# A change to a kernel

A Trainium2 kernel in Tile for eight cores. Each change is traced through the code before it is run; then its result is given, and at the end why.

## The inputs

From the reference program:

~~~python
kernel_name = 'mk_prb_d1_jaxref_r4_38bd3c'
_drawn_inputs = setup_float32
def setup_float32(seed: int=0):
    np.random.seed(seed)
    _w = jnp.asarray
    def _L0_attn_setup():
        import jax, jax.numpy as jnp
        import numpy as np
        K_FACTOR = 0.5
        key = jax.random.key(0)
        k1, k2, k3, k4 = jax.random.split(key, 4)
        B, S, H, I = (1, 512, 1024, 2752)
        x = jax.random.normal(k1, (B, S, H), dtype=jnp.float32)
        w_gate = jax.random.normal(k2, (I, H), dtype=jnp.float32) * 0.02
        w_up = jax.random.normal(k3, (I, H), dtype=jnp.float32) * 0.02
        w_down = jax.random.normal(k4, (H, I), dtype=jnp.float32) * 0.02
        return {'x': x, 'w_gate': w_gate, 'w_up': w_up, 'w_down': w_down}
    _L0_attn_in = _L0_attn_setup()
    def _L0_ffn_setup():
        import jax, jax.numpy as jnp
        import numpy as np
        HID, INT, LAT, NE, K = (1024, 2048, 512, 8, 2)
        LN_EPS = 1e-05
        def _layernorm(x, gamma, beta):
            mu = jnp.mean(x, axis=-1, keepdims=True)
            var = jnp.var(x, axis=-1, keepdims=True)
            return (x - mu) * jax.lax.rsqrt(var + LN_EPS) * gamma + beta
        key = jax.random.key(0)
        ks = jax.random.split(key, 8)
        s = lambda d: 1.0 / np.sqrt(d)
        return {'hidden_states': jax.random.normal(ks[0], (4, 512, HID), jnp.float32), 'gate_w': jax.random.normal(ks[1], (HID, NE), jnp.float32) * s(HID), 'up_w': jax.random.normal(ks[2], (HID, INT), jnp.float32) * s(HID), 'down_w': jax.random.normal(ks[3], (INT, HID), jnp.float32) * s(INT), 'fc1_w': jax.random.normal(ks[4], (HID, LAT), jnp.float32) * s(HID), 'fc2_w': jax.random.normal(ks[5], (LAT, HID), jnp.float32) * s(LAT), 'expert_w': jax.random.normal(ks[6], (LAT, LAT), jnp.float32), 'ln_gamma': jnp.ones((HID,), jnp.float32), 'ln_beta': jnp.zeros((HID,), jnp.float32)}
    _L0_ffn_in = _L0_ffn_setup()
    _d = {'L0_attn_x': _L0_attn_in['x'], 'L0_attn_w_gate': _L0_attn_in['w_gate'], 'L0_attn_w_up': _L0_attn_in['w_up'], 'L0_attn_w_down': _L0_attn_in['w_down'], 'L0_ffn_gate_w': _L0_ffn_in['gate_w'], 'L0_ffn_up_w': _L0_ffn_in['up_w'], 'L0_ffn_down_w': _L0_ffn_in['down_w'], 'L0_ffn_fc1_w': _L0_ffn_in['fc1_w'], 'L0_ffn_fc2_w': _L0_ffn_in['fc2_w'], 'L0_ffn_expert_w': _L0_ffn_in['expert_w'], 'L0_ffn_ln_gamma': _L0_ffn_in['ln_gamma'], 'L0_ffn_ln_beta': _L0_ffn_in['ln_beta']}
    _x0 = _d['L0_attn_x']
    _d['L0_attn_x'] = jax.random.normal(jax.random.fold_in(jax.random.key(0), 1), (4, 512, 1024), dtype=_x0.dtype)
    del _x0
    return _d
def setup_float32(seed=0):
    import zlib
    import numpy as np
    out = dict(_drawn_inputs(seed))
    spreads = {'L0_ffn_ln_gamma': (1.0, 0.2), 'L0_ffn_ln_beta': (0.0, 0.1)}
    factors = {}
    for name, (base, spread) in spreads.items():
        noise = np.random.default_rng([zlib.crc32(name.encode()), seed]).standard_normal(out[name].shape)
        drawn = base * np.exp(spread * noise) if base else spread * noise
        out[name] = jnp.asarray(drawn.astype(out[name].dtype))
    for name, factor in factors.items():
        out[name] = (out[name] * factor).astype(out[name].dtype)
    return out
def setup_inputs():
    return {k: jnp.asarray(v).astype(jnp.bfloat16) for k, v in setup_float32(0).items()}
~~~

## The kernel

This version passes the check below.

~~~python
from concourse import mybir
import concourse.bass as bass
from concourse.libnrt import PhysicalAddress, get_dma_mask_from_physical, logical_to_physical_core_id
AF = mybir.ActivationFunctionType
ALU = mybir.AluOpType
BF = mybir.dt.bfloat16
F32 = mybir.dt.float32
I16 = mybir.dt.int16
KB = 1024
I_DIM = 2752
NCH = 22
KEEP0 = 1376
FIRST, SECOND = 1, 0
PARTS = ((FIRST, 0, 512), (FIRST, 512, 512), (SECOND, 0, 512), (SECOND, 512, 256), (SECOND, 768, 256))
NCHUNKS = [(0, 512), (512, 512), (1024, 512), (1536, 512), (2048, 512), (2560, 192)]
GP = [(0, 512), (512, 512), (1024, 1024), (2048, 704)]
UP = [(0, 1024), (1024, 1024), (2048, 704)]
GROUPS = [list(range(8))]
def input_shard_spec():
    a8 = ("core_a", "core_b", "hbm")
    return {
        "L0_attn_x": (("core_a", "core_b"), "hbm", None),
        "L0_attn_w_gate": (None, a8),
        "L0_attn_w_up": (None, a8),
        "L0_attn_w_down": (a8, None),
    }
def kernel(tc, ins, outs):
    nc = tc.nc
    x_d = ins["L0_attn_x"][0, :, :].rearrange("(t p) h -> p t h", p=128)
    with tc.sbuf_pool(name="arena", bufs=1) as ar, tc.sbuf_pool(name="small", bufs=1) as sm, tc.psum_pool(
        name="mm", bufs=6
    ) as pm, tc.psum_pool(name="tr", bufs=2) as pt, tc.manual_schedule():
        gT = ar.tile([128, 8, I_DIM], BF, name="gT", offset=0)
        dT = ar.tile([128, 8, NCH, 128], BF, name="dT", offset=0)
        uT = ar.tile([128, 8, I_DIM], BF, name="uT", offset=44 * KB)
        fin = ar.tile([128, 2, 8, 1024], BF, name="fin", offset=44 * KB)
        y = ar.tile([128, 2, 1024], F32, name="y", offset=76 * KB)
        xb = ar.tile([128, 2, 1024], BF, name="xb", offset=84 * KB)
        upw = ar.tile([128, 8, 2048], BF, name="upw", offset=88 * KB)
        dnw = ar.tile([128, 16, 1024], BF, name="dnw", offset=88 * KB)
        fc1 = ar.tile([128, 8, 512], BF, name="fc1", offset=120 * KB)
        exw = ar.tile([128, 4, 512], BF, name="exw", offset=128 * KB)
        fc2 = ar.tile([128, 4, 1024], BF, name="fc2", offset=132 * KB)
        gam = ar.tile([128, 1024], BF, name="gam", offset=120 * KB)
        bet = ar.tile([128, 1024], BF, name="bet", offset=122 * KB)
        x2 = ar.tile([128, 2, 1024], BF, name="x2", offset=124 * KB)
        S0 = 140 * KB
        W5 = 5632
        s_t = [ar.tile([128, I_DIM], BF, name="s%d" % t, offset=S0 + t * W5) for t in range(2)]
        ab = [ar.tile([128, I_DIM], BF, name="ab%d" % t, offset=S0 + (2 + t) * W5) for t in range(2)]
        su = [ar.tile([128, I_DIM], BF, name="su%d" % t, offset=S0 + (4 + t) * W5) for t in range(2)]
        pT = [ar.tile([128, NCH, 128], BF, name="pT%d" % t, offset=S0 + t * W5) for t in range(2)]
        junk = [ar.tile([128, I_DIM], BF, name="junk%d" % t, offset=S0 + (6 + t) * W5) for t in range(2)]
        g_T = ar.tile([128, I_DIM], BF, name="g_T", offset=S0 + 7 * W5)
        u_T = ar.tile([128, I_DIM], BF, name="u_T", offset=S0 + 4 * W5)
        d_T = ar.tile([128, NCH, 128], BF, name="d_T", offset=S0 + 8 * W5)
        R0 = S0 + 9 * W5
        xT = ar.tile([128, 8, 256], BF, name="xT", offset=R0)
        hT = ar.tile([128, 16, 256], BF, name="hT", offset=R0 + 4 * KB)
        xl = ar.tile([128, 4, 256], BF, name="xl", offset=R0 + 12 * KB)
        eo = ar.tile([128, 4, 256], BF, name="eo", offset=R0 + 14 * KB)
        x1 = ar.tile([128, 2, 1024], BF, name="x1", offset=S0 + 2 * W5)
        xn = ar.tile([128, 2, 1024], BF, name="xn", offset=S0 + 3 * W5)
        rl = ar.tile([128, 2, 512], BF, name="rl", offset=S0 + 1 * W5)
        idn = sm.tile([128, 128], BF, name="idn")
        gw = sm.tile([128, 8, 8], BF, name="gw")
        st = sm.tile([128, 2, 2, 6], F32, name="st")
        mv = sm.tile([128, 2, 2], F32, name="mv")
        rstd = sm.tile([128, 2], F32, name="rstd")
        eps = sm.tile([128, 1], F32, name="eps")
        mhalf = sm.tile([128, 1], F32, name="mhalf")
        lg = sm.tile([128, 2, 8], F32, name="lg")
        t8 = sm.tile([128, 2, 8], F32, name="t8")
        rw = sm.tile([128, 2], F32, name="rw")
        cand = sm.tile([128, 1], F32, name="cand")
        cnt = sm.tile([128, 1], F32, name="cnt")
        okb = sm.tile([128, 1], F32, name="okb")
        nb = sm.tile([128, 1], F32, name="nb")
        asum = sm.tile([128, 1], F32, name="asum")
        q = sm.tile([128, 1], F32, name="q")
        thr = [sm.tile([128, 1], F32, name="thr%d" % t) for t in range(2)]
        upw_d = ins["L0_ffn_up_w"][:, :].rearrange("(c p) f -> p c f", p=128)
        def upw_load(i):
            nc.sync.dma_start(out=upw[:, :, 512 * i : 512 * i + 512], in_=upw_d[:, :, 512 * i : 512 * i + 512])
        for t in range(2):
            nc.sync.dma_start(out=x1[:, t, :], in_=x_d[:, t, :])
        upw_load(0)
        nc.sync.dma_start_transpose(out=g_T[:, None, :], in_=ins["L0_attn_w_gate"][:, :])
        upw_load(1)
        nc.sync.dma_start_transpose(out=u_T[:, None, :], in_=ins["L0_attn_w_up"][:, :])
        upw_load(2)
        upw_load(3)
        def mm_tile():
            return pm.tile([128, 512], F32, name="mmp")
        def tr_tile():
            return pt.tile([128, 8, 128], BF, name="trp")
        nc.gpsimd.memset(idn[:], 0.0)
        nc.gpsimd.affine_select(
            out=idn[:], in_=idn[:], pattern=[[-1, 128]], compare_op=ALU.not_equal, fill=1.0, base=0, channel_multiplier=1
        )
        nc.gpsimd.memset(eps[:], 1e-5)
        nc.gpsimd.memset(mhalf[:], -0.5)
        nc.vector.memset(cand[:], 16384.0)
        nc.vector.memset(nb[:], 0.5 - 16384.0)
        def ln_stats(src, t):
            for c in range(2):
                nc.vector.bn_stats(out=st[:, t, c, :], in_=src[:, t, 512 * c : 512 * c + 512])
            nc.vector.bn_aggr(out=mv[:, t, :], in_=st[:, t, :, :])
            nc.gpsimd.tensor_tensor(out=rstd[:, t : t + 1], in0=mv[:, t, 1:2], in1=eps[:], op=ALU.add)
            nc.gpsimd.tensor_tensor(out=rstd[:, t : t + 1], in0=rstd[:, t : t + 1], in1=mhalf[:], op=ALU.pow)
        def ln_norm(dst, src, t):
            nc.vector.tensor_scalar(
                out=dst[:, t, :],
                in0=src[:, t, :],
                scalar1=mv[:, t, 0:1],
                scalar2=rstd[:, t : t + 1],
                op0=ALU.subtract,
                op1=ALU.mult,
            )
        warm = mm_tile()
        for i in range(7):
            nc.tensor.matmul(warm[:], lhsT=x1[:, 0, 0:128], rhs=x1[:, 0, 0:512], start=(i == 0), stop=(i == 6))
        ln_stats(x1, 0)
        ln_stats(x1, 1)
        for t in range(2):
            ln_norm(xn, x1, t)
            tp = tr_tile()
            for c in range(8):
                nc.tensor.transpose(tp[:, c, :], xn[:, t, 128 * c : 128 * c + 128], idn[:])
            ev = nc.scalar.copy if t == 0 else nc.vector.tensor_copy
            ev(out=xT[:, :, 128 * t : 128 * t + 128], in_=tp[:])
        def gcast(cc, k, dst, src, o, n):
            inc = cc.remote_dma_broadcast_einops(
                dst[:, :, o : o + n], src[:, o : o + n], remote_sem=cc.sems[k], repeat="R p f -> S p R f"
            )
            cc.wait_inc(cc.sems[k], inc, acquire=[dst[:, :, o : o + n]])
        with tc.collective(replica_groups=GROUPS, shared_outs=[gT[:], uT[:]], sems=7) as cc:
            for i, (o, n) in enumerate(GP):
                gcast(cc, i, gT, g_T, o, n)
            for i, (o, n) in enumerate(UP):
                gcast(cc, 4 + i, uT, u_T, o, n)
        for j in range(8):
            ps = mm_tile()
            for b in range(2):
                i = 2 * j + b
                for c in range(8):
                    nc.tensor.matmul(
                        ps[:, 256 * b : 256 * b + 256],
                        lhsT=upw[:, c, 128 * i : 128 * i + 128],
                        rhs=xT[:, c, :],
                        start=(c == 0),
                        stop=(c == 7),
                    )
            nc.scalar.activation(out=rl[:, j % 2, :], in_=ps[:], func=AF.Relu)
            nc.vector.tensor_tensor(
                out=hT[:, 2 * j : 2 * j + 2, :].rearrange("p a b -> p (a b)"), in0=ps[:], in1=rl[:, j % 2, :], op=ALU.mult
            )
        def proj(t, w, o, n):
            ps = mm_tile()
            for c in range(8):
                nc.tensor.matmul(
                    ps[:, 0:n],
                    lhsT=xT[:, c, 128 * t : 128 * t + 128],
                    rhs=w[:, c, o : o + n],
                    start=(c == 0),
                    stop=(c == 7),
                )
            return ps
        def gate(t, k):
            o, n = NCHUNKS[k]
            ps = proj(t, gT, o, n)
            a = nc.scalar.activation(out=s_t[t][:, o : o + n], in_=ps[:, 0:n], func=AF.Silu)
            nc.vector.tensor_scalar(
                out=ab[t][:, o : o + n].bitcast(I16),
                in0=s_t[t][:, o : o + n].bitcast(I16),
                scalar1=0x7FFF,
                scalar2=None,
                op0=ALU.bitwise_and,
            )
            return a
        def d_search(t):
            bit = 16384
            while bit >= 1:
                nc.vector.tensor_scalar(
                    out=junk[0][:].bitcast(I16),
                    in0=ab[t][:].bitcast(I16),
                    scalar1=cand[:],
                    scalar2=None,
                    op0=ALU.is_lt,
                    op1=ALU.add,
                    accum_out=cnt[:],
                )
                nc.vector.tensor_scalar(
                    out=okb[:], in0=cnt[:], scalar1=float(KEEP0), scalar2=float(bit), op0=ALU.is_le, op1=ALU.mult
                )
                last = bit == 1
                nc.vector.scalar_tensor_tensor(
                    out=thr[t][:] if last else cand[:],
                    in0=okb[:],
                    scalar=-1.0 if last else -bit / 2.0,
                    in1=cand[:],
                    op0=ALU.add,
                    op1=ALU.add,
                )
                bit //= 2
                yield
        def a_search(t):
            bit = 16384
            while bit >= 1:
                nc.scalar.activation(
                    out=junk[1][:], in_=ab[t][:].bitcast(I16), func=AF.Sign, bias=nb[:], scale=1.0, accum_out=asum[:]
                )
                nc.scalar.activation(out=q[:], in_=asum[:], func=AF.Sign, bias=1.0, scale=1.0)
                if bit > 1:
                    nc.scalar.activation(out=nb[:], in_=q[:], func=AF.Identity, bias=nb[:], scale=-bit / 2.0)
                bit //= 2
                yield
        ds, as_ = d_search(FIRST), a_search(SECOND)
        def dstep(n=1):
            for _ in range(n):
                next(ds, None)
        def astep(n=1):
            for _ in range(n):
                next(as_, None)
        for k in range(2):
            gate(SECOND, k)
            gate(FIRST, k)
        for k in range(2, 6):
            gate(SECOND, k)
        astep()
        gate(FIRST, 2)
        astep()
        gate(FIRST, 3)
        silu = gate(FIRST, 4)
        astep()
        gate(FIRST, 5)
        def late(load):
            tc.add_manual_dep(
                load.ins,
                silu.ins.name,
                mybir.DependencyInfo(mybir.DependencyClass.Sync, mybir.DependencyReason.DATA),
                reason="load after the gate exchange",
            )
        dnw_d = ins["L0_ffn_down_w"][:, :].rearrange("(c p) f -> p c f", p=128)
        late(nc.sync.dma_start_transpose(out=d_T[:, 0:21, :], in_=ins["L0_attn_w_down"][:, 0:2688]))
        late(nc.sync.dma_start_transpose(out=d_T[:, 21:22, :], in_=ins["L0_attn_w_down"][:, 2624:2752]))
        late(nc.sync.dma_start(out=gw[:], in_=ins["L0_ffn_gate_w"][:, :].rearrange("(c p) f -> p c f", p=128)))
        late(nc.sync.dma_start(out=fc1[:], in_=ins["L0_ffn_fc1_w"][:, :].rearrange("(c p) f -> p c f", p=128)))
        for i in range(4):
            late(nc.sync.dma_start(out=dnw[:, 4 * i : 4 * i + 4, :], in_=dnw_d[:, 4 * i : 4 * i + 4, :]))
        late(nc.sync.dma_start(out=exw[:], in_=ins["L0_ffn_expert_w"][:, :].rearrange("(c p) f -> p c f", p=128)))
        late(nc.sync.dma_start(out=fc2[:], in_=ins["L0_ffn_fc2_w"][:, :].rearrange("(c p) f -> p c f", p=128)))
        with tc.collective(replica_groups=GROUPS, shared_outs=[dT[:]], sems=2) as cc:
            for i in range(2):
                inc = cc.remote_dma_broadcast_einops(
                    dT[:, :, 11 * i : 11 * i + 11, :].rearrange("p r c f -> p r (c f)"),
                    d_T[:, 11 * i : 11 * i + 11, :].rearrange("p c f -> p (c f)"),
                    remote_sem=cc.sems[i],
                    repeat="R p f -> S p R f",
                )
                cc.wait_inc(cc.sems[i], inc, acquire=[dT[:, :, 11 * i : 11 * i + 11, :]])
        for k, (o, n) in enumerate(NCHUNKS):
            for t in (FIRST, SECOND):
                ps = proj(t, uT, o, n)
                nc.vector.tensor_tensor(out=su[t][:, o : o + n], in0=ps[:, 0:n], in1=s_t[t][:, o : o + n], op=ALU.mult)
            dstep()
            astep()
        def latent(src, w, dst, kk, j):
            ps = mm_tile()
            for b in range(2):
                m = 2 * j + b
                for c in range(kk):
                    nc.tensor.matmul(
                        ps[:, 256 * b : 256 * b + 256],
                        lhsT=w[:, c, 128 * m : 128 * m + 128],
                        rhs=src[:, c, :],
                        start=(c == 0),
                        stop=(c == kk - 1),
                    )
            nc.scalar.copy(out=dst[:, 2 * j : 2 * j + 2, :].rearrange("p a b -> p (a b)"), in_=ps[:])
        astep()
        latent(xT, fc1, xl, 8, 0)
        latent(xT, fc1, xl, 8, 1)
        lps = mm_tile()
        for t in range(2):
            for c in range(8):
                nc.tensor.matmul(
                    lps[:, 8 * t : 8 * t + 8],
                    lhsT=xT[:, c, 128 * t : 128 * t + 128],
                    rhs=gw[:, c, :],
                    start=(c == 0),
                    stop=(c == 7),
                )
        dstep(3)
        nc.vector.tensor_copy(out=lg[:].rearrange("p a b -> p (a b)"), in_=lps[:, 0:16])
        for t in range(2):
            nc.vector.max(out=t8[:, t, :], in_=lg[:, t, :])
            nc.vector.tensor_tensor(out=rw[:, t : t + 1], in0=t8[:, t, 0:1], in1=t8[:, t, 1:2], op=ALU.add)
        def ffn_down(pss, t, c0, c1):
            for c in range(c0, c1):
                for hh in range(2):
                    nc.tensor.matmul(
                        pss[hh][:],
                        lhsT=hT[:, c, 128 * t : 128 * t + 128],
                        rhs=dnw[:, c, 512 * hh : 512 * hh + 512],
                        start=(c == 0),
                        stop=(c == 15),
                    )
        def shared_out(pss, t):
            for hh in range(2):
                nc.scalar.copy(out=y[:, t, 512 * hh : 512 * hh + 512], in_=pss[hh][:])
        def routed(t):
            for hh in range(2):
                ps = mm_tile()
                for c in range(4):
                    nc.tensor.matmul(
                        ps[:],
                        lhsT=eo[:, c, 128 * t : 128 * t + 128],
                        rhs=fc2[:, c, 512 * hh : 512 * hh + 512],
                        start=(c == 0),
                        stop=(c == 3),
                    )
                sl = slice(512 * hh, 512 * hh + 512)
                nc.vector.scalar_tensor_tensor(
                    out=y[:, t, sl], in0=ps[:], scalar=rw[:, t : t + 1], in1=y[:, t, sl], op0=ALU.mult, op1=ALU.add
                )
        def mask(t):
            for lo in (0, 1024, 2048):
                hi = min(lo + 1024, I_DIM)
                nc.vector.scalar_tensor_tensor(
                    out=su[t][:, lo:hi],
                    in0=ab[t][:, lo:hi].bitcast(I16),
                    scalar=thr[t][:],
                    in1=su[t][:, lo:hi],
                    op0=ALU.is_ge,
                    op1=ALU.mult,
                )
        def ln_out(t):
            ln_stats(y, t)
            ln_norm(y, y, t)
            nc.gpsimd.tensor_tensor(out=y[:, t, :], in0=y[:, t, :], in1=gam[:], op=ALU.mult)
            nc.gpsimd.tensor_tensor(out=y[:, t, :], in0=y[:, t, :], in1=xb[:, t, :], op=ALU.add)
        def p_transpose(t):
            for g, (c0, n) in enumerate(((0, 8), (8, 8), (16, 6))):
                tp = tr_tile()
                for c in range(c0, c0 + n):
                    col = 128 * c if c < 21 else I_DIM - 128
                    nc.tensor.transpose(tp[:, c - c0, :], su[t][:, col : col + 128], idn[:])
                nc.scalar.copy(out=pT[t][:, c0 : c0 + n, :], in_=tp[:, 0:n, :])
        astep(3)
        sh1 = [mm_tile() for hh in range(2)]
        ffn_down(sh1, FIRST, 0, 16)
        shared_out(sh1, FIRST)
        latent(xl, exw, eo, 4, 0)
        latent(xl, exw, eo, 4, 1)
        dstep(15)
        sh2 = [mm_tile() for hh in range(2)]
        ffn_down(sh2, SECOND, 0, 8)
        routed(FIRST)
        ffn_down(sh2, SECOND, 8, 16)
        astep(15)
        nc.vector.scalar_tensor_tensor(
            out=thr[SECOND][:], in0=q[:], scalar=0.5, in1=nb[:], op0=ALU.mult, op1=ALU.subtract
        )
        shared_out(sh2, SECOND)
        nc.sync.dma_start(out=gam[:], in_=ins["L0_ffn_ln_gamma"][:].partition_broadcast(128))
        nc.sync.dma_start(out=bet[:], in_=ins["L0_ffn_ln_beta"][:].partition_broadcast(128))
        nc.sync.dma_start(out=x2[:], in_=x_d)
        o_d = outs[0].rearrange("a b h -> (a b) h").rearrange("(r t p) h -> p t r h", t=2, p=128)
        with tc.collective(replica_groups=GROUPS, shared_outs=[fin[:]], sems=5) as cc:
            for t in range(2):
                nc.gpsimd.tensor_tensor(out=xb[:, t, :], in0=bet[:], in1=x2[:, t, :], op=ALU.add)
            mask(FIRST)
            p_transpose(FIRST)
            ln_out(FIRST)
            mask(SECOND)
            routed(SECOND)
            ln_out(SECOND)
            for i, (t, lo, n) in enumerate(PARTS):
                if i == 1:
                    p_transpose(SECOND)
                ps = mm_tile()
                for c in range(NCH):
                    r0 = 0 if c < 21 else 64
                    nc.tensor.matmul(
                        ps[:, 0:n],
                        lhsT=pT[t][r0:128, c, :],
                        rhs=dT[r0:128, lo // 128 : (lo + n) // 128, c, :],
                        start=(c == 0),
                        stop=(c == NCH - 1),
                    )
                sl = slice(lo, lo + n)
                nc.vector.tensor_tensor(out=fin[:, t, 0, sl], in0=ps[:, 0:n], in1=y[:, t, sl], op=ALU.add)
            for arm in tc.SwitchCoreId([mybir.EngineType.Pool, mybir.EngineType.SP], n=512):
                rank = arm.logical % 8
                first = arm.logical - rank
                phys = [logical_to_physical_core_id(first + r, arm.node_id_4, trn_type="TRN2") for r in range(8)]
                masks = [get_dma_mask_from_physical(p, phys[0]) for p in phys]
                if rank == 0:
                    cc.wait_entry_barrier(synchronizes=[fin[:, :, 1:8, :]])
                for i, (t, lo, n) in enumerate(PARTS):
                    sl = slice(lo, lo + n)
                    if rank == 0:
                        cc.wait_inc(
                            cc.sems[i], sum(m.bit_count() for m in masks[1:]), acquire=[fin[:, t, 1:8, sl]]
                        )
                        nc.sync.dma_start(out=o_d[:, t, :, sl], in_=fin[:, t, :, sl])
                    else:
                        to = PhysicalAddress.from_phys(phys[0])
                        cc.remote_dma(
                            fin[:, t, rank, sl],
                            fin[:, t, 0, sl],
                            remote_sem=cc.sems[i],
                            pid=to.pnc,
                            routing_id=to.rid,
                            dma_engine_mask=masks[rank],
                        )
~~~

## The check

Each version is built for the chip and then run in the instruction-level simulator with its race detector on. The run must end, and the outputs must be finite and agree with the reference within bounds. A version can fail by a data race, a semaphore race, a deadlock, NaN or inf, wrong values, a read of memory that it has not written, or a refusal by the build. The simulator fills memory that was never written with NaN and refuses most reads of bytes that still belong to an earlier tile. Tile gives a tile its slot at its first write; tiles of one tag take their slots in the order in which the code first writes them, while other ready work may be reordered; a deadlock over slots is found when the kernel is built.

## Change 1, to the kernel above

~~~diff
--- before.py
+++ after.py
@@ -39,20 +39,20 @@
         upw = ar.tile([128, 8, 2048], BF, name="upw", offset=88 * KB)
         dnw = ar.tile([128, 16, 1024], BF, name="dnw", offset=88 * KB)
         fc1 = ar.tile([128, 8, 512], BF, name="fc1", offset=120 * KB)
-        exw = ar.tile([128, 4, 512], BF, name="exw", offset=128 * KB)
-        fc2 = ar.tile([128, 4, 1024], BF, name="fc2", offset=132 * KB)
+        exw = ar.tile([128, 4, 512], BF, name="exw", offset=44 * KB)
+        fc2 = ar.tile([128, 4, 1024], BF, name="fc2", offset=48 * KB)
+        sT = ar.tile([128, 2, NCH, 128], BF, name="sT", offset=128 * KB)
         gam = ar.tile([128, 1024], BF, name="gam", offset=120 * KB)
         bet = ar.tile([128, 1024], BF, name="bet", offset=122 * KB)
         x2 = ar.tile([128, 2, 1024], BF, name="x2", offset=124 * KB)
         S0 = 140 * KB
         W5 = 5632
-        s_t = [ar.tile([128, I_DIM], BF, name="s%d" % t, offset=S0 + t * W5) for t in range(2)]
+        s_t = [ar.tile([128, NCH * 128], BF, name="s%d" % t, offset=S0 + t * W5) for t in range(2)]
         ab = [ar.tile([128, I_DIM], BF, name="ab%d" % t, offset=S0 + (2 + t) * W5) for t in range(2)]
-        su = [ar.tile([128, I_DIM], BF, name="su%d" % t, offset=S0 + (4 + t) * W5) for t in range(2)]
-        pT = [ar.tile([128, NCH, 128], BF, name="pT%d" % t, offset=S0 + t * W5) for t in range(2)]
+        pT = ar.tile([128, NCH, 256], BF, name="pT", offset=S0 + 4 * W5)
         junk = [ar.tile([128, I_DIM], BF, name="junk%d" % t, offset=S0 + (6 + t) * W5) for t in range(2)]
         g_T = ar.tile([128, I_DIM], BF, name="g_T", offset=S0 + 7 * W5)
-        u_T = ar.tile([128, I_DIM], BF, name="u_T", offset=S0 + 4 * W5)
+        u_T = ar.tile([128, I_DIM], BF, name="u_T", offset=S0 + 8 * W5)
         d_T = ar.tile([128, NCH, 128], BF, name="d_T", offset=S0 + 8 * W5)
         R0 = S0 + 9 * W5
         xT = ar.tile([128, 8, 256], BF, name="xT", offset=R0)
@@ -63,12 +63,13 @@
         xn = ar.tile([128, 2, 1024], BF, name="xn", offset=S0 + 3 * W5)
         rl = ar.tile([128, 2, 512], BF, name="rl", offset=S0 + 1 * W5)
         idn = sm.tile([128, 128], BF, name="idn")
+        ones = sm.tile([128, 128], BF, name="ones")
+        diag = sm.tile([128, 128], BF, name="diag")
+        thrB = [sm.tile([128, 128], BF, name="thrB%d" % t) for t in range(2)]
         gw = sm.tile([128, 8, 8], BF, name="gw")
         st = sm.tile([128, 2, 2, 6], F32, name="st")
         mv = sm.tile([128, 2, 2], F32, name="mv")
         rstd = sm.tile([128, 2], F32, name="rstd")
-        eps = sm.tile([128, 1], F32, name="eps")
-        mhalf = sm.tile([128, 1], F32, name="mhalf")
         lg = sm.tile([128, 2, 8], F32, name="lg")
         t8 = sm.tile([128, 2, 8], F32, name="t8")
         rw = sm.tile([128, 2], F32, name="rw")
@@ -78,18 +79,22 @@
         nb = sm.tile([128, 1], F32, name="nb")
         asum = sm.tile([128, 1], F32, name="asum")
         q = sm.tile([128, 1], F32, name="q")
-        thr = [sm.tile([128, 1], F32, name="thr%d" % t) for t in range(2)]
+        scr = sm.tile([128, 3], BF, name="scr")
+        thr = [sm.tile([128, 1], I16, name="thr%d" % t) for t in range(2)]
         upw_d = ins["L0_ffn_up_w"][:, :].rearrange("(c p) f -> p c f", p=128)
-        def upw_load(i):
-            nc.sync.dma_start(out=upw[:, :, 512 * i : 512 * i + 512], in_=upw_d[:, :, 512 * i : 512 * i + 512])
+        def upw_load(lo, n):
+            nc.sync.dma_start(out=upw[:, :, lo : lo + n], in_=upw_d[:, :, lo : lo + n])
         for t in range(2):
-            nc.sync.dma_start(out=x1[:, t, :], in_=x_d[:, t, :])
-        upw_load(0)
+            for h in range(2):
+                nc.sync.dma_start(out=x1[:, t, 512 * h : 512 * h + 512], in_=x_d[:, t, 512 * h : 512 * h + 512])
+        upw_load(0, 256)
+        upw_load(256, 256)
+        upw_load(512, 512)
         nc.sync.dma_start_transpose(out=g_T[:, None, :], in_=ins["L0_attn_w_gate"][:, :])
-        upw_load(1)
+        upw_load(1024, 512)
         nc.sync.dma_start_transpose(out=u_T[:, None, :], in_=ins["L0_attn_w_up"][:, :])
-        upw_load(2)
-        upw_load(3)
+        upw_load(1536, 256)
+        upw_load(1792, 256)
         def mm_tile():
             return pm.tile([128, 512], F32, name="mmp")
         def tr_tile():
@@ -98,16 +103,16 @@
         nc.gpsimd.affine_select(
             out=idn[:], in_=idn[:], pattern=[[-1, 128]], compare_op=ALU.not_equal, fill=1.0, base=0, channel_multiplier=1
         )
-        nc.gpsimd.memset(eps[:], 1e-5)
-        nc.gpsimd.memset(mhalf[:], -0.5)
+        nc.gpsimd.memset(ones[:], 1.0)
         nc.vector.memset(cand[:], 16384.0)
         nc.vector.memset(nb[:], 0.5 - 16384.0)
-        def ln_stats(src, t):
-            for c in range(2):
-                nc.vector.bn_stats(out=st[:, t, c, :], in_=src[:, t, 512 * c : 512 * c + 512])
+        def bn(src, t, c):
+            nc.vector.bn_stats(out=st[:, t, c, :], in_=src[:, t, 512 * c : 512 * c + 512])
+        def ln_scale(t):
             nc.vector.bn_aggr(out=mv[:, t, :], in_=st[:, t, :, :])
-            nc.gpsimd.tensor_tensor(out=rstd[:, t : t + 1], in0=mv[:, t, 1:2], in1=eps[:], op=ALU.add)
-            nc.gpsimd.tensor_tensor(out=rstd[:, t : t + 1], in0=rstd[:, t : t + 1], in1=mhalf[:], op=ALU.pow)
+            nc.gpsimd.tensor_scalar(
+                out=rstd[:, t : t + 1], in0=mv[:, t, 1:2], scalar1=1e-5, scalar2=-0.5, op0=ALU.add, op1=ALU.pow
+            )
         def ln_norm(dst, src, t):
             nc.vector.tensor_scalar(
                 out=dst[:, t, :],
@@ -118,17 +123,23 @@
                 op1=ALU.mult,
             )
         warm = mm_tile()
-        for i in range(7):
-            nc.tensor.matmul(warm[:], lhsT=x1[:, 0, 0:128], rhs=x1[:, 0, 0:512], start=(i == 0), stop=(i == 6))
-        ln_stats(x1, 0)
-        ln_stats(x1, 1)
+        for i in range(6):
+            nc.tensor.matmul(warm[:], lhsT=x1[:, 0, 0:128], rhs=x1[:, 0, 0:512], start=(i == 0), stop=(i == 5))
+        bn(x1, 0, 0)
+        bn(x1, 0, 1)
+        ln_scale(0)
+        bn(x1, 1, 0)
+        ln_norm(xn, x1, 0)
+        bn(x1, 1, 1)
+        ln_scale(1)
+        ln_norm(xn, x1, 1)
         for t in range(2):
-            ln_norm(xn, x1, t)
             tp = tr_tile()
             for c in range(8):
                 nc.tensor.transpose(tp[:, c, :], xn[:, t, 128 * c : 128 * c + 128], idn[:])
-            ev = nc.scalar.copy if t == 0 else nc.vector.tensor_copy
-            ev(out=xT[:, :, 128 * t : 128 * t + 128], in_=tp[:])
+            for h in range(2):
+                ev = nc.vector.tensor_copy if (t, h) == (1, 0) else nc.scalar.copy
+                ev(out=xT[:, 4 * h : 4 * h + 4, 128 * t : 128 * t + 128], in_=tp[:, 4 * h : 4 * h + 4, :])
         def gcast(cc, k, dst, src, o, n):
             inc = cc.remote_dma_broadcast_einops(
                 dst[:, :, o : o + n], src[:, o : o + n], remote_sem=cc.sems[k], repeat="R p f -> S p R f"
@@ -139,22 +150,34 @@
                 gcast(cc, i, gT, g_T, o, n)
             for i, (o, n) in enumerate(UP):
                 gcast(cc, 4 + i, uT, u_T, o, n)
-        for j in range(8):
-            ps = mm_tile()
-            for b in range(2):
-                i = 2 * j + b
-                for c in range(8):
-                    nc.tensor.matmul(
-                        ps[:, 256 * b : 256 * b + 256],
-                        lhsT=upw[:, c, 128 * i : 128 * i + 128],
-                        rhs=xT[:, c, :],
-                        start=(c == 0),
-                        stop=(c == 7),
-                    )
+        u_in = nc.gpsimd.tensor_copy(out=scr[:], in_=uT[:, 0, 1000:2751:875])
+        def up_mm(ps, j, b, lo, n):
+            i = 2 * j + b
+            for c in range(8):
+                nc.tensor.matmul(
+                    ps[:, 256 * b + lo : 256 * b + lo + n],
+                    lhsT=upw[:, c, 128 * i : 128 * i + 128],
+                    rhs=xT[:, c, lo : lo + n],
+                    start=(c == 0),
+                    stop=(c == 7),
+                )
+        def up_out(ps, j):
             nc.scalar.activation(out=rl[:, j % 2, :], in_=ps[:], func=AF.Relu)
             nc.vector.tensor_tensor(
                 out=hT[:, 2 * j : 2 * j + 2, :].rearrange("p a b -> p (a b)"), in0=ps[:], in1=rl[:, j % 2, :], op=ALU.mult
             )
+        early = [mm_tile() for j in range(2)]
+        for t in range(2):
+            for j in range(2):
+                for b in range(2):
+                    up_mm(early[j], j, b, 128 * t, 128)
+        for j in range(2):
+            up_out(early[j], j)
+        for j in range(2, 8):
+            ps = mm_tile()
+            for b in range(2):
+                up_mm(ps, j, b, 0, 256)
+            up_out(ps, j)
         def proj(t, w, o, n):
             ps = mm_tile()
             for c in range(8):
@@ -169,15 +192,16 @@
         def gate(t, k):
             o, n = NCHUNKS[k]
             ps = proj(t, gT, o, n)
-            a = nc.scalar.activation(out=s_t[t][:, o : o + n], in_=ps[:, 0:n], func=AF.Silu)
-            nc.vector.tensor_scalar(
-                out=ab[t][:, o : o + n].bitcast(I16),
-                in0=s_t[t][:, o : o + n].bitcast(I16),
-                scalar1=0x7FFF,
-                scalar2=None,
-                op0=ALU.bitwise_and,
-            )
-            return a
+            for lo, m, at in ((0, n, o),) if n == 512 else ((0, 128, o), (64, 128, o + 128)):
+                nc.scalar.activation(out=s_t[t][:, at : at + m], in_=ps[:, lo : lo + m], func=AF.Silu)
+            for at, m, to in ((o, n, o),) if n == 512 else ((o, 128, o), (o + 192, 64, o + 128)):
+                nc.vector.tensor_scalar(
+                    out=ab[t][:, to : to + m].bitcast(I16),
+                    in0=s_t[t][:, at : at + m].bitcast(I16),
+                    scalar1=0x7FFF,
+                    scalar2=None,
+                    op0=ALU.bitwise_and,
+                )
         def d_search(t):
             bit = 16384
             while bit >= 1:
@@ -231,25 +255,25 @@
         gate(FIRST, 2)
         astep()
         gate(FIRST, 3)
-        silu = gate(FIRST, 4)
+        gate(FIRST, 4)
         astep()
         gate(FIRST, 5)
-        def late(load):
+        def after_u(load):
             tc.add_manual_dep(
                 load.ins,
-                silu.ins.name,
+                u_in.ins.name,
                 mybir.DependencyInfo(mybir.DependencyClass.Sync, mybir.DependencyReason.DATA),
-                reason="load after the gate exchange",
+                reason="transpose after the up exchange",
             )
         dnw_d = ins["L0_ffn_down_w"][:, :].rearrange("(c p) f -> p c f", p=128)
-        late(nc.sync.dma_start_transpose(out=d_T[:, 0:21, :], in_=ins["L0_attn_w_down"][:, 0:2688]))
-        late(nc.sync.dma_start_transpose(out=d_T[:, 21:22, :], in_=ins["L0_attn_w_down"][:, 2624:2752]))
-        late(nc.sync.dma_start(out=gw[:], in_=ins["L0_ffn_gate_w"][:, :].rearrange("(c p) f -> p c f", p=128)))
-        late(nc.sync.dma_start(out=fc1[:], in_=ins["L0_ffn_fc1_w"][:, :].rearrange("(c p) f -> p c f", p=128)))
+        after_u(nc.sync.dma_start_transpose(out=d_T[:, 0:21, :], in_=ins["L0_attn_w_down"][:, 0:2688]))
+        after_u(nc.sync.dma_start_transpose(out=d_T[:, 21:22, :], in_=ins["L0_attn_w_down"][:, 2624:2752]))
+        for t in (FIRST, SECOND):
+            after_u(nc.sync.dma_start_transpose(out=sT[:, t, :, :], in_=s_t[t][:]))
+        nc.sync.dma_start(out=gw[:], in_=ins["L0_ffn_gate_w"][:, :].rearrange("(c p) f -> p c f", p=128))
+        nc.sync.dma_start(out=fc1[:], in_=ins["L0_ffn_fc1_w"][:, :].rearrange("(c p) f -> p c f", p=128))
         for i in range(4):
-            late(nc.sync.dma_start(out=dnw[:, 4 * i : 4 * i + 4, :], in_=dnw_d[:, 4 * i : 4 * i + 4, :]))
-        late(nc.sync.dma_start(out=exw[:], in_=ins["L0_ffn_expert_w"][:, :].rearrange("(c p) f -> p c f", p=128)))
-        late(nc.sync.dma_start(out=fc2[:], in_=ins["L0_ffn_fc2_w"][:, :].rearrange("(c p) f -> p c f", p=128)))
+            nc.sync.dma_start(out=dnw[:, 4 * i : 4 * i + 4, :], in_=dnw_d[:, 4 * i : 4 * i + 4, :])
         with tc.collective(replica_groups=GROUPS, shared_outs=[dT[:]], sems=2) as cc:
             for i in range(2):
                 inc = cc.remote_dma_broadcast_einops(
@@ -259,12 +283,24 @@
                     repeat="R p f -> S p R f",
                 )
                 cc.wait_inc(cc.sems[i], inc, acquire=[dT[:, :, 11 * i : 11 * i + 11, :]])
-        for k, (o, n) in enumerate(NCHUNKS):
-            for t in (FIRST, SECOND):
-                ps = proj(t, uT, o, n)
-                nc.vector.tensor_tensor(out=su[t][:, o : o + n], in0=ps[:, 0:n], in1=s_t[t][:, o : o + n], op=ALU.mult)
-            dstep()
-            astep()
+        for jj in range(11):
+            ps = mm_tile()
+            for b in range(2):
+                i = 2 * jj + b
+                col = 128 * i if i < 21 else I_DIM - 128
+                for c in range(8):
+                    nc.tensor.matmul(
+                        ps[:, 256 * b : 256 * b + 256],
+                        lhsT=uT[:, c, col : col + 128],
+                        rhs=xT[:, c, :],
+                        start=(c == 0),
+                        stop=(c == 7),
+                    )
+            nc.scalar.copy(out=pT[:, 2 * jj : 2 * jj + 2, :].rearrange("p a b -> p (a b)"), in_=ps[:])
+            if jj % 2:
+                astep()
+        nc.sync.dma_start(out=exw[:], in_=ins["L0_ffn_expert_w"][:, :].rearrange("(c p) f -> p c f", p=128))
+        nc.sync.dma_start(out=fc2[:], in_=ins["L0_ffn_fc2_w"][:, :].rearrange("(c p) f -> p c f", p=128))
         def latent(src, w, dst, kk, j):
             ps = mm_tile()
             for b in range(2):
@@ -291,7 +327,7 @@
                     start=(c == 0),
                     stop=(c == 7),
                 )
-        dstep(3)
+        dstep(15)
         nc.vector.tensor_copy(out=lg[:].rearrange("p a b -> p (a b)"), in_=lps[:, 0:16])
         for t in range(2):
             nc.vector.max(out=t8[:, t, :], in_=lg[:, t, :])
@@ -324,45 +360,57 @@
                 nc.vector.scalar_tensor_tensor(
                     out=y[:, t, sl], in0=ps[:], scalar=rw[:, t : t + 1], in1=y[:, t, sl], op0=ALU.mult, op1=ALU.add
                 )
-        def mask(t):
-            for lo in (0, 1024, 2048):
-                hi = min(lo + 1024, I_DIM)
-                nc.vector.scalar_tensor_tensor(
-                    out=su[t][:, lo:hi],
-                    in0=ab[t][:, lo:hi].bitcast(I16),
-                    scalar=thr[t][:],
-                    in1=su[t][:, lo:hi],
-                    op0=ALU.is_ge,
-                    op1=ALU.mult,
-                )
+        def signed(t):
+            nc.vector.tensor_tensor(
+                out=pT[:, :, 128 * t : 128 * t + 128],
+                in0=pT[:, :, 128 * t : 128 * t + 128],
+                in1=sT[:, t, :, :],
+                op=ALU.mult,
+            )
+            sb = sT[:, t, :, :].bitcast(I16)
+            nc.vector.tensor_scalar(out=sb, in0=sb, scalar1=0x7FFF, scalar2=None, op0=ALU.bitwise_and)
+        def spread(t):
+            nc.vector.tensor_tensor(
+                out=diag[:], in0=idn[:], in1=thr[t][:].bitcast(BF).to_broadcast([128, 128]), op=ALU.mult
+            )
+            ps = mm_tile()
+            nc.tensor.matmul(ps[:, 0:128], lhsT=ones[:], rhs=diag[:], start=True, stop=True)
+            return ps
+        def mask(t, ps):
+            nc.vector.tensor_copy(out=thrB[t][:], in_=ps[:, 0:128])
+            for lo, hi in ((0, 6), (6, 14), (14, 22)):
+                m = sT[:, t, lo:hi, :]
+                p = pT[:, lo:hi, 128 * t : 128 * t + 128]
+                nc.vector.tensor_tensor(
+                    out=m, in0=m, in1=thrB[t][:, None, :].to_broadcast([128, hi - lo, 128]), op=ALU.is_ge
+                )
+                nc.vector.tensor_tensor(out=p, in0=p, in1=m, op=ALU.mult)
         def ln_out(t):
-            ln_stats(y, t)
+            bn(y, t, 0)
+            bn(y, t, 1)
+            ln_scale(t)
             ln_norm(y, y, t)
             nc.gpsimd.tensor_tensor(out=y[:, t, :], in0=y[:, t, :], in1=gam[:], op=ALU.mult)
             nc.gpsimd.tensor_tensor(out=y[:, t, :], in0=y[:, t, :], in1=xb[:, t, :], op=ALU.add)
-        def p_transpose(t):
-            for g, (c0, n) in enumerate(((0, 8), (8, 8), (16, 6))):
-                tp = tr_tile()
-                for c in range(c0, c0 + n):
-                    col = 128 * c if c < 21 else I_DIM - 128
-                    nc.tensor.transpose(tp[:, c - c0, :], su[t][:, col : col + 128], idn[:])
-                nc.scalar.copy(out=pT[t][:, c0 : c0 + n, :], in_=tp[:, 0:n, :])
-        astep(3)
+        signed(FIRST)
+        astep(2)
         sh1 = [mm_tile() for hh in range(2)]
         ffn_down(sh1, FIRST, 0, 16)
+        tps = spread(FIRST)
+        signed(SECOND)
+        mask(FIRST, tps)
         shared_out(sh1, FIRST)
         latent(xl, exw, eo, 4, 0)
         latent(xl, exw, eo, 4, 1)
-        dstep(15)
+        astep(15)
         sh2 = [mm_tile() for hh in range(2)]
-        ffn_down(sh2, SECOND, 0, 8)
+        ffn_down(sh2, SECOND, 0, 16)
         routed(FIRST)
-        ffn_down(sh2, SECOND, 8, 16)
-        astep(15)
+        shared_out(sh2, SECOND)
+        routed(SECOND)
         nc.vector.scalar_tensor_tensor(
             out=thr[SECOND][:], in0=q[:], scalar=0.5, in1=nb[:], op0=ALU.mult, op1=ALU.subtract
         )
-        shared_out(sh2, SECOND)
         nc.sync.dma_start(out=gam[:], in_=ins["L0_ffn_ln_gamma"][:].partition_broadcast(128))
         nc.sync.dma_start(out=bet[:], in_=ins["L0_ffn_ln_beta"][:].partition_broadcast(128))
         nc.sync.dma_start(out=x2[:], in_=x_d)
@@ -370,21 +418,18 @@
         with tc.collective(replica_groups=GROUPS, shared_outs=[fin[:]], sems=5) as cc:
             for t in range(2):
                 nc.gpsimd.tensor_tensor(out=xb[:, t, :], in0=bet[:], in1=x2[:, t, :], op=ALU.add)
-            mask(FIRST)
-            p_transpose(FIRST)
             ln_out(FIRST)
-            mask(SECOND)
-            routed(SECOND)
             ln_out(SECOND)
             for i, (t, lo, n) in enumerate(PARTS):
                 if i == 1:
-                    p_transpose(SECOND)
+                    tps = spread(SECOND)
+                    mask(SECOND, tps)
                 ps = mm_tile()
                 for c in range(NCH):
                     r0 = 0 if c < 21 else 64
                     nc.tensor.matmul(
                         ps[:, 0:n],
-                        lhsT=pT[t][r0:128, c, :],
+                        lhsT=pT[r0:128, c, 128 * t : 128 * t + 128],
                         rhs=dT[r0:128, lo // 128 : (lo + n) // 128, c, :],
                         start=(c == 0),
                         stop=(c == NCH - 1),
~~~

### Trace

1. Hunks in order.
- Layout: exw moves to 44 KB, fc2 to 48 KB, and sT is new at 128 KB. s_t widens to 2816 columns, pT becomes one [128,22,256] tile at S0+4·W5, su goes, and u_T moves onto d_T's bytes.
- Small tiles: ones, diag, thrB and scr are added, eps and mhalf leave, and thr becomes I16.
- Head: x and upw loads are split, LN is reordered with a fused Pool `tensor_scalar`, and xT evacuation is split in halves.
- `u_in` reads uT on Pool. The first up tiles are built in token halves.
- `gate` duplicates its tail. `late` becomes `after_u`, and s_t is transposed into sT.
- The up projection now writes pT transposed; exw and fc2 load after it.
- Mask becomes `signed`, `spread`, `mask`. Search steps and `routed(SECOND)` move.

2. Space. S0 = 143360. sT takes 2·22·128·2 = 11264 bytes, 131072 to 142336, below S0 and above fc1's end at 131072. s_t is exactly 5632 bytes. pT is 11264 = 2·W5, ending where junk0 begins. The arena ends at 194048 + 16384 = 210432. Small tiles, each padded to 32 bytes: idn, ones and diag 768; thrB 512; gw 128; st 96; mv and rstd 64; lg and t8 128; rw, cand, cnt, okb, nb, asum, q and scr 256; thr 64. That is 2016, so the end is 212448, under the usable space of about 212,800.

3. Head. upw loads cover 0–256, 256–512, 512–1024, 1024–1536, 1536–1792 and 1792–2048, all 2048 columns. Are the statistics ready at each `ln_norm`? `bn(x1,0,0)`, `bn(x1,0,1)` and `ln_scale(0)` precede the first, and likewise for t=1. The fused op computes (var+1e-5)^-0.5, as the two old ops did, on SBUF operands that Pool may touch. For t=1, Vector and Scalar both read tp's bank; the PSUM page of the Trainium skill makes even two reads of one bank × quadrant a collision. Tile's bank tracking orders two engines within one tensor, so the copies serialize.

4. Early PSUM groups. For j=0 the writes are columns 0–127 (b=0) and 256–383 (b=1) at t=0, then 128–255 and 384–511 at t=1. Could a later start destroy an earlier half? Each eight-matmul group ends before the next start in that bank; the Trainium skill's PSUM page says a starting matmul clears bits and not data. All 512 columns are written before `up_out`.

5. u_T and d_T share bytes. `uT[:, 0, 1000:2751:875]` names 1000, 1875 and 2750: three elements, one in each UP chunk, matching scr's width. So `u_in` follows all three arrival waits, and the transposes into `d_T` and `sT` wait on it through `after_u`. That proves arrivals here, not completion of this core's reads of u_T. The overlap of d_T's write with u_T as a send source is an address dependency that Tile records. Pool reaches `u_in` in order with nothing behind it that it needs, so no cycle forms. Transposes all issue from one queue, and Tile orders them against sends.

6. Tail columns. In gate k=5, o=2560: PSUM 0–127 goes to s_t 2560–2687, and PSUM 64–191 goes to 2688–2815, which are original columns 2624–2751. For ab, s_t 2560–2687 goes to 2560, and s_t 2752–2815 (originals 2688–2751) goes to 2688–2751. All 2816 s_t columns and all 2752 ab columns are written. The transpose gives sT[p,t,c,f] = s_t[f,128c+p], the form d_T uses. For i=21, pT uses column 2624, matching; the last matmul takes rows 64–127 only, so duplicates are not counted.

7. Reused uT bytes. exw and fc2 overwrite 44–56 KB after the jj loop; their DMAs wait on Tensor's reads of uT and on `u_in`. Could fin, also at 44 KB, land on fc2 too early? `routed(SECOND)` now runs before `with tc.collective(... shared_outs=[fin[:]]`, so the last fc2 read precedes the entry, and local fin writes carry the overlap dependency. y at 76 KB and xb at 84 KB remain past fc2.

8. Thresholds. d_search: cand starts at 16384, moves by bit/2, and at bit 1 thr = cand or cand−1, an integer within int16. `dstep(15)` finishes before `spread(FIRST)`. a_search: 3 steps in the gates, 5 at odd jj, 1, 2, then up to 15 requested, so all 15 run before thr[SECOND]. There thr = 0.5q − nb = cand or cand−1, again an integer. Bitcast to BF gives the threshold magnitude itself, a finite order statistic.

9. Spreading. diag = idn·thr; ones.T @ diag gives thr[n] on every partition, one nonzero term, exact in fp32 and in the bf16 copy. Nonnegative bf16 values order as their integer patterns, so `is_ge` on |s| matches the old mask. pT is multiplied by signed s before `bitwise_and` strips sT, in that order on Vector with Tile's dependencies. pT rounds up to bf16 first; that is one added rounding, small against bf16 weights. Pieces 0–6, 6–14 and 14–22 cover all chunks.

10. Cycles over slots. From lps: sh1 two, spread one, latent two, sh2 two, routed four. When `spread(FIRST)` stalls Tensor on Vector's search, Vector's `tensor_copy` of lps needs only matmuls already issued. sh2 and the four routed tiles fill six slots; Scalar's `shared_out(sh2)` waits only on finished matmuls. exw's load waits on the jj loop, which needs no latent. At i=1, Vector evacuates part 0 before building diag, and part 0 is ahead of `spread` on Tensor. No cycle appears.

11. Forecast. No fault follows from the lines. The riskiest new access is d_T's transpose over u_T, closed by `after_u` on `u_in` plus the address overlap; next is fin over fc2, closed by moving `routed(SECOND)` ahead of the collective. The remaining doubt is the builder's acceptance of the SBUF-to-SBUF transpose and the Pool `pow` form. The version should pass.

Verdict before the run: it passes the check (chance of passing: 77 in 100).

### Result

The version was refused by the build.

~~~text
AssertionError: tensor_scalar on nc.gpsimd: op0=add and op1=pow must each be one of bypass, add, subtract, mult, max, min, is_equal, is_gt, is_ge, is_le, is_lt, the Pool engine's TENSOR_SCALAR op set (neuron-cc: NCC_IXCG966 "Instruction engine check failed (Pool)"; a bit-vector op pair is a Vector-engine-only form there, NCC_IBIR766). not_equal and the bit-vector ops run on nc.vector.tensor_scalar; divide, pow, mod and abs_max on neither engine's tensor_scalar
~~~

## Trying a fix

The message names `tensor_scalar` on `nc.gpsimd` with `op0=add` and `op1=pow`; its list of legal Pool operators has `add` and `bypass` but not `pow`, and it bars `pow` from Vector's `tensor_scalar` too. The one printed call with that pair is in `ln_scale`, where change 1 fused the two `tensor_tensor` steps of `ln_stats`. Step 3 checked that the value, (var+1e-5)^-0.5, was unchanged, but not which instruction may carry `pow`. The repair has to supply the power through a legal form. The kernel that passed used a Pool `tensor_tensor` with `ALU.pow` and `mhalf`. The add can stay a `tensor_scalar` with its immediate, so `eps` need not return; `mhalf` and its memset must. No other printed `tensor_scalar` uses `pow`.

~~~diff
--- before.py
+++ after.py
@@ -71,4 +71,5 @@
         mv = sm.tile([128, 2, 2], F32, name="mv")
         rstd = sm.tile([128, 2], F32, name="rstd")
+        mhalf = sm.tile([128, 1], F32, name="mhalf")
         lg = sm.tile([128, 2, 8], F32, name="lg")
         t8 = sm.tile([128, 2, 8], F32, name="t8")
@@ -105,4 +106,5 @@
         )
         nc.gpsimd.memset(ones[:], 1.0)
+        nc.gpsimd.memset(mhalf[:], -0.5)
         nc.vector.memset(cand[:], 16384.0)
         nc.vector.memset(nb[:], 0.5 - 16384.0)
@@ -112,6 +114,7 @@
             nc.vector.bn_aggr(out=mv[:, t, :], in_=st[:, t, :, :])
             nc.gpsimd.tensor_scalar(
-                out=rstd[:, t : t + 1], in0=mv[:, t, 1:2], scalar1=1e-5, scalar2=-0.5, op0=ALU.add, op1=ALU.pow
-            )
+                out=rstd[:, t : t + 1], in0=mv[:, t, 1:2], scalar1=1e-5, scalar2=None, op0=ALU.add
+            )
+            nc.gpsimd.tensor_tensor(out=rstd[:, t : t + 1], in0=rstd[:, t : t + 1], in1=mhalf[:], op=ALU.pow)
         def ln_norm(dst, src, t):
             nc.vector.tensor_scalar(
~~~

The `tensor_scalar` now carries only `add`, which the message lists, and the power is again the `tensor_tensor` form that built before. `mhalf` adds 32 padded bytes: 2016 becomes 2048, and the end moves from 212448 to 212480, below about 212,800. The build stopped early, so later new forms remain untried: the SBUF-to-SBUF transpose into `sT`, the broadcast of the bitcast threshold, and `d_T` over `u_T`. Those carry most of the remaining risk. Chance of passing: 73 in 100.

The patched version passed the check.

The run confirms that the build accepts `add` in a Pool `tensor_scalar` with `scalar2=None`, and that the forms the forecast called untried pass the check; the patched version was not run on a chip. The patch cures the fault for the check. It gives up the one-instruction fusion and the removal of `mhalf`, but keeps `eps` out. Restoring both old `tensor_tensor` instructions was another place to mend.

## Why change 1 failed

The builder tests each operation of a `tensor_scalar` against the set that this instruction has on its engine, not against everything the engine can compute, and `pow` is in neither Pool's set nor Vector's; the rule comes from the message. Before the change, the power went through another form, `nc.gpsimd.tensor_tensor` with `in1=mhalf[:]`, which the build accepted. The pairing with `add` is not the fault: each operation must be in the set, so `pow` without `add` would be refused there too.

On a chip. The build refuses this version, so no program exists and nothing reaches a chip.

The trace in hindsight. Step 3 went wrong: "The fused op computes (var+1e-5)^-0.5, as the two old ops did, on SBUF operands that Pool may touch." It assumed that an operation legal in one Pool form is legal in another. Step 11 named "the Pool `pow` form" as a doubt, yet left it undecided and wrongly concluded "The version should pass." The printed code gave a hint: the passing kernel kept `eps` and `mhalf` only to feed `tensor_tensor`, and no `tensor_scalar` of that kernel, on any engine, used `pow`. The exact set had to be known.

Step 10's count holds: sh2 takes two tiles, and `routed(FIRST)` and `routed(SECOND)` two each, six in all for the six slots of `mm`. Its conclusion of no cycle agrees with the patched version, which leaves those lines unchanged and passes. Step 2's small-tile sum of 2016 bytes recounts correctly for the failing version.

To carry over. When a change moves an operation into a `tensor_scalar`, by fusion or otherwise, check it against that instruction's set on that engine: `pow`, accepted in Pool's `tensor_tensor`, is refused in `tensor_scalar` on Pool and on Vector.
